# A change to a kernel

A Trainium2 kernel in raw Bass for eight cores. Each change is traced through the code before it is run; then its result is given, and at the end why.

## The inputs

From the reference program:

~~~python
kernel_name = 'mk_adj_resnorm_d1_adj_256_132656'
_drawn_inputs = setup_inputs
def setup_inputs(seed: int = 0):
    np.random.seed(seed)
    _w = jnp.asarray
    def _rec_inputs():
        import jax
        import jax.numpy as jnp
        _gk = jax.random.key(seed)
        x = -0.0005207 + 1.001 * jax.random.normal(jax.random.fold_in(_gk, 1), (8192, 256), jnp.float32)
        _w = (1.0 + jnp.arange(8192, dtype=jnp.float32)) ** -0.5
        _w = _w / _w.mean()
        _pij = jnp.clip(0.000488281 * _w[:, None] * _w[None, :], 0.0, 1.0)
        _a = jax.random.uniform(jax.random.fold_in(_gk, 2), (8192, 8192)) < _pij
        adj = _a.astype(jnp.int32)
        return x, adj
    x, adj = _rec_inputs()
    def _L0_gnn_setup():
        import jax, jax.numpy as jnp
        import numpy as np
        N, IN_DIM, OUT_DIM = (8192, 256, 256)
        NEG_INF = -1000000000.0
        key = jax.random.key(seed)
        k1, k2, k3, k4 = jax.random.split(key, 4)
        X = jax.random.normal(k1, (N, IN_DIM), dtype=jnp.float32)
        A = jax.random.randint(k2, (N, N), 0, 2).astype(jnp.int32)
        W_fc = jax.random.normal(k3, (IN_DIM, OUT_DIM), dtype=jnp.float32) * (1.0 / np.sqrt(IN_DIM))
        b_fc = jnp.zeros((OUT_DIM,), dtype=jnp.float32)
        w_att = jax.random.normal(k4, (2 * OUT_DIM,), dtype=jnp.float32) * (1.0 / np.sqrt(2 * OUT_DIM))
        b_att = jnp.zeros((), dtype=jnp.float32)
        return {'X': X, 'A': A, 'W_fc': W_fc, 'b_fc': b_fc, 'w_att': w_att, 'b_att': b_att}
    _L0_gnn_all = _L0_gnn_setup()
    _L0_gnn_in = {k: v for k, v in _L0_gnn_all.items() if k in ('W_fc', 'b_fc', 'w_att', 'b_att', )}
    del _L0_gnn_all
    return {
        "x": x,
        "adj": adj,
        "L0_gnn_W_fc": _L0_gnn_in["W_fc"],
        "L0_gnn_b_fc": _L0_gnn_in["b_fc"],
        "L0_gnn_w_att": _L0_gnn_in["w_att"],
        "L0_gnn_b_att": _L0_gnn_in["b_att"],
    }
def setup_inputs(seed=0):
    import zlib
    import numpy as np
    out = dict(_drawn_inputs(seed))
    spreads = {'L0_gnn_b_fc': (0.0, 0.1)}
    factors = {}
    for name, (base, spread) in spreads.items():
        noise = np.random.default_rng([zlib.crc32(name.encode()), seed]).standard_normal(out[name].shape)
        drawn = base * np.exp(spread * noise) if base else spread * noise
        out[name] = jnp.asarray(drawn.astype(out[name].dtype))
    for name, factor in factors.items():
        out[name] = (out[name] * factor).astype(out[name].dtype)
    return out
~~~

## The kernel

This version passes the check below. Parts that the changes do not touch are left out, as marked.

~~~python
from contextlib import ExitStack, contextmanager
from math import e as EULER, log
import numpy as np
import concourse.bass as bass
from concourse import mybir
F32 = mybir.dt.float32
F16 = mybir.dt.float16
BF16 = mybir.dt.bfloat16
I32 = mybir.dt.int32
ALU = mybir.AluOpType
ACT = mybir.ActivationFunctionType
AX = mybir.AxisListType
CORES = 8
P = 128
N = 8192
D = 256
KD = D // P
ATT = 2 * KD
WT_COLS = tuple(ATT + k * (D + 1) for k in range(KD + 1))
E1 = D + 1
GS = E1 + 1
ROWS = N // CORES
HALVES = 2
IT = ROWS // HALVES // P
RT = HALVES * IT
HW = IT * P
JT = 4
NB = N // P // JT
NT = NB * JT
CW = JT * HW
XW = JT * D
SIDE = 384
SEG_BLOCKS = (1, 1, 2, 3, 3, 3, 3)
SEGS = len(SEG_BLOCKS)
SEG_START = tuple(sum(SEG_BLOCKS[:s]) for s in range(SEGS + 1))
LAST_BLOCKS = 3
TRANSPOSE_STEP, PROJECT_STEP = 1, 3
RAW, MSK, GR = 5, 6, 4
CHUNKS = [(b, h) for b in range(NB - LAST_BLOCKS) for h in range(HALVES)]
CHUNKS += [(b, h) for h in range(HALVES) for b in range(NB - LAST_BLOCKS, NB)]
NCH = len(CHUNKS)
AT = {c: n for n, c in enumerate(CHUNKS)}
OPENED = {AT[(b, 0)]: b for b in range(NB)}
PARTS = 2
WARM_UP, WARM_ON, WARM_LAST = 23, 24, 24
SOURCE_SLOT, BIAS_SLOT, SUM_SLOT, FOLD_SLOT, GUARD_SLOT = 6, 19, 9, 25, 27
ROW_LOADS_AFTER = 15
CONSTANTS = 12
EPS = 1e-5
NEG_INF = -1.0e9
SCALE = 2.0 ** 10
TINY = 2.0 ** -60
RANGE_MAX, SCORE_MAX, W_MAX, VAR_MAX = 8.0, 1024.0, 2.0, 1.0e30
G_MAX, G_MIN, G_SRC, G_W, G_CONST, G_RANGE, G_ROWS = range(7)
GUARDS = G_ROWS + RT
def segment_of(b):
    return max(s for s in range(SEGS) if SEG_START[s] <= b)
def score_slot(q):
    s = segment_of(q)
    first, slots = AT[(SEG_START[s - 1], 0)], 2 * SEG_BLOCKS[s - 1]
    return first + max(0, slots - 3 - (SEG_START[s + 1] - 1 - q))
def top_slot(s):
    return score_slot(SEG_START[s + 1] - 1)
SPREAD_AT = (None, 1, 3, 6, 12, 18, 24)
SPREAD_BANK = (0, 0, 1, 4, 5, 6, 7)
SPREADS = {n: s for s, n in enumerate(SPREAD_AT) if s}
TOTAL_PIECES = ((6, 0, SIDE - E1), (7, SIDE - E1, 2 * (SIDE - E1)), (5, 2 * (SIDE - E1), D))
SCORED_IN = {n: [q for q in range(1, NB) if score_slot(q) == n] for n in range(NCH)}
TOP_STARTS = {top_slot(s): s for s in range(1, SEGS)}
def build(nc, x_nodes, adjT, WT, W_b, out):
    with ExitStack() as ctx:
        def sb(name, shape, dt=F32):
            return ctx.enter_context(nc.sbuf_tensor(name, shape, dt))
        def sem(name):
            return ctx.enter_context(nc.semaphore(name))
        x_all = sb("x_all", [P, NT, D])
        G = sb("G", [P, GR * JT, 2, GS], F16)
# ... lines 78 to 82 left out
        ZT = sb("ZT", [P, 2, D])
# ... lines 84 to 94 left out
        prior = sb("prior", [P, E1])
        s_dst = sb("s_dst", [P, NT])
        s_src = sb("s_src", [P, RT])
        e = sb("e", [P, NT])
        top_part = sb("top_part", [P, SEGS])
        top = sb("top", [P, SEGS])
        shift = sb("shift", [P, 1])
        above = sb("above", [P, NT])
        euler = sb("euler", [P, JT])
        top_drop = sb("top_drop", [P, SEGS])
        rescale = sb("rescale", [P, SEGS])
        guard = sb("guard", [P, G_ROWS])
        limit = sb("limit", [P, G_ROWS])
        within = sb("within", [P, GUARDS])
        held = sb("held", [P, 1])
        wtop = sb("wtop", [P, 4])
        flag = sb("flag", [P, 1], I32)
# ... lines 112 to 121 left out
        banks = ctx.enter_context(nc.psum_tensor("banks", [P, 8, 512], F32))
# ... lines 123 to 127 left out
        x_in = [sem(f"x_in{b}") for b in range(NB)]
# ... lines 129 to 131 left out
        score_set, src_set = sem("score_set"), sem("src_set")
        top_part_set, diag_set, top_mm, top_set = sem("top_part_set"), sem("diag_set"), sem("top_mm"), sem("top_set")
        shift_set, above_set, drop_set = sem("shift_set"), sem("above_set"), sem("drop_set")
        e_set, rescale_set = sem("e_set"), sem("rescale_set")
        den_hi_set, den_set, hi_set, g_set = sem("den_hi_set"), sem("den_set"), sem("hi_set"), sem("g_set")
        mask0_set, mask_set = sem("mask0_set"), sem("mask_set")
        mm_done, tile_done = sem("mm_done"), sem("tile_done")
        rescaled = [sem("rescaled0"), sem("rescaled1")]
        xsum_set, fold_set, prior_mm, prior_set = sem("xsum_set"), sem("fold_set"), sem("prior_mm"), sem("prior_set")
# ... lines 141 to 143 left out
            def __init__(self, path):
                self.zf_set, self.rden_set = sem(path + "_zf_set"), sem(path + "_rden_set")
                self.zt_mm, self.zt_set, self.y_mm = sem(path + "_zt_mm"), sem(path + "_zt_set"), sem(path + "_y_mm")
                self.y_set, self.stats_set, self.mv_set = sem(path + "_y_set"), sem(path + "_stats_set"), sem(path + "_mv_set")
                self.var_set, self.rstd_set, self.shift_set = sem(path + "_var_set"), sem(path + "_rstd_set"), sem(path + "_shift_set")
                self.out_dve, self.out_act = sem(path + "_out_dve"), sem(path + "_out_act")
        fast, slow = Finish("fast"), Finish("slow")
# ... lines 151 to 154 left out
        def mask_made(n, part=PARTS - 1):
            return mask_set, (n - 1) * PARTS + part + 1
        def raw_there(n):
            return raw_in[n % RAW], 16 * (n // RAW + (n % RAW > 0))
        def mask_part(part):
            return slice(part * CW // PARTS, (part + 1) * CW // PARTS)
        def bank(r):
            return banks[:, r, :]
        def side(r):
            return banks[:, r, SIDE:SIDE + P]
        def g_slot(b):
            return G[:, b % GR * JT:(b % GR + 1) * JT, :, :]
        def block_done(b):
            return AT[(b, 1)] + 1
# ... lines 169 to 175 left out
        def transpose_sums(pe, f, r):
            pe.wait_ge(f.zf_set, r + 1)
            for k in range(KD):
                last = nc.tensor.transpose(bank(r)[:, k * P:(k + 1) * P], Zf[:, r % IT, k * P:(k + 1) * P], ident[:, :])
            last.then_inc(f.zt_mm, 1)
        def transposed(act, f, r):
            act.wait_ge(f.zt_mm, r + 1)
            if r >= 2:
                act.wait_ge(f.y_mm, r - 1)
            nc.scalar.activation(ZT[:, r % 2, :], bank(r)[:, 0:D], ACT.Copy).then_inc(f.zt_set, 1)
        def y_bank(r):
            return bank(r)[:, D:2 * D]
        def project(pe, f, r):
            pe.wait_ge(f.zt_set, r + 1)
            for k in range(KD):
                last = nc.tensor.matmul(y_bank(r), ZT[:, r % 2, k * P:(k + 1) * P], Wsb[:, k, :], start=(k == 0), stop=(k == KD - 1))
            last.then_inc(f.y_mm, 1)
        def reciprocal(dve, f, r):
            dve.wait_ge(f.zf_set, r + 1)
            nc.vector.reciprocal(rden[:, r:r + 1], Zf[:, r % IT, D:E1]).then_inc(f.rden_set, 1)
        def residual(dve, f, r):
            dve.wait_ge(f.y_mm, r + 1)
            dve.wait_ge(f.rden_set, r + 1)
            nc.vector.scalar_tensor_tensor(out=y[:, r, :], in0=y_bank(r), scalar=rden[:, r:r + 1],
                                           in1=xb[:, r, :], op0=ALU.mult, op1=ALU.add).then_inc(f.y_set, 1)
        def moments(dve, f, r):
            dve.wait_ge(f.y_set, r + 1)
            nc.vector.bn_stats(stats[:, r, :], y[:, r, :]).then_inc(f.stats_set, 1)
        def deviation(dve, f, r):
            dve.wait_ge(f.stats_set, r + 1)
            nc.vector.bn_aggr(mv[:, r, :], stats[:, r, :]).then_inc(f.mv_set, 1)
        def end_of(dve, f, r):
            residual(dve, f, r)
            moments(dve, f, r)
            deviation(dve, f, r)
        def inverse_deviation(pool, f, r):
            pool.wait_ge(f.mv_set, r + 1)
            nc.gpsimd.tensor_scalar(var[:, r:r + 1], mv[:, r, 1:2], EPS, None, ALU.add).then_inc(f.var_set, 1)
            pool.wait_ge(f.var_set, r + 1)
            nc.gpsimd.tensor_tensor(rstd[:, r:r + 1], var[:, r:r + 1], mhalf[:, :], ALU.pow).then_inc(f.rstd_set, 1)
        def on_act(r):
            return IT <= r < RT - 1
        def mean_shift(pool, f, r):
            pool.wait_ge(f.rstd_set, r + 1)
            nc.gpsimd.tensor_scalar(shift_out[:, r:r + 1], mv[:, r, 0:1], rstd[:, r:r + 1], -1.0, ALU.mult, ALU.mult)\
              .then_inc(f.shift_set, 1)
        def normalise_act(act, f, r):
            act.wait_ge(f.shift_set, r - IT + 1)
            nc.scalar.activation(y[:, r, :], y[:, r, :], ACT.Identity, bias=shift_out[:, r:r + 1],
                                 scale=rstd[:, r:r + 1]).then_inc(f.out_act, 1)
        def normalise_dve(dve, f, r):
            dve.wait_ge(f.rstd_set, r + 1)
            nc.vector.tensor_scalar(y[:, r, :], y[:, r, :], mv[:, r, 0:1], rstd[:, r:r + 1],
                                    ALU.subtract, ALU.mult).then_inc(f.out_dve, 1)
        def store(sp, f, r0, r1, done):
            on_dve = sum(not on_act(r) for r in range(r1))
            if any(not on_act(r) for r in range(r0, r1)):
                sp.wait_ge(f.out_dve, on_dve)
            if r1 > on_dve and any(on_act(r) for r in range(r0, r1)):
                sp.wait_ge(f.out_act, r1 - on_dve)
            sp.dma_start(out[:, r0 * D:r1 * D], y[:, r0:r1, :].rearrange("p r d -> p (r d)")).then_inc(done, 16)
        block = ctx.enter_context(nc.Block())
        @contextmanager
        def general_path(engine, ahead, name):
            again = engine.value_load(flag[0:1, 0:1], min_val=0, max_val=1)
            engine.br_cond(again == 0, name, block.end_bb).branch_hint(ahead)
            with nc.body(name, valid_engines=[engine.engine]):
                yield
                engine.br(block.end_bb)
        @block.sync
        def _(sp):
            ahead = sp.mark_branch_hint_location()
            def load_nodes(q):
                sp.dma_start(x_all[:, q * JT:(q + 1) * JT, :], x_nodes[q].rearrange("p (t d) -> p t d", t=JT))\
                  .then_inc(x_in[q], 16)
            for k, (c0, c1) in enumerate(((0, WT_COLS[1]), (WT_COLS[1], WT_COLS[2]))):
                sp.dma_start(att_WT[:, c0:c1], WT[:, c0:c1]).then_inc(wt_in[k], 16)
            for n, (b, h) in enumerate(CHUNKS):
                if n:
                    for q in SCORED_IN[n]:
                        load_nodes(q)
                if n == RAW:
                    sp.wait_ge(mask0_set, JT)
                elif n > RAW:
                    sp.wait_ge(*mask_made(n - RAW))
                if n == 0:
                    for part in range(2):
                        at = slice(part * CW // 2, (part + 1) * CW // 2)
                        sp.dma_start(raw[:, 0, at], adjT[b, h, :, at]).then_inc(raw0_in[part], 16)
                    for q in SCORED_IN[0]:
                        load_nodes(q)
                else:
                    sp.dma_start(raw[:, n % RAW, :], adjT[b, h]).then_inc(raw_in[n % RAW], 16)
                if n == ROW_LOADS_AFTER:
                    sp.dma_start(row_consts[:, :], W_b).then_inc(consts_in, 16)
            store(sp, fast, 0, IT, stored)
            store(sp, fast, IT, RT - 2, stored)
            store(sp, fast, RT - 2, RT - 1, stored)
            store(sp, fast, RT - 1, RT, stored)
            sp.wait_ge(flag_set, 1)
            sp.wait_ge(stored, 16 * 4)
            with general_path(sp, ahead, "general_sp"):
                for h in range(HALVES):
                    for step in range(2 * NB):
                        n = 2 * NB * h + step
                        if n >= 2:
                            sp.wait_ge(gen_raw_used, n - 1)
                        sp.dma_start(raw[:, n % 2, :], adjT[step % NB, h]).then_inc(gen_raw_in[n % 2], 16)
                store(sp, slow, 0, RT, gen_stored)
                sp.wait_ge(gen_stored, 16)
        @block.gpsimd
        def _(pool):
            ahead = pool.mark_branch_hint_location()
            nc.gpsimd.memset(ones[:, :], 1.0).then_inc(const_set, 1)
            nc.gpsimd.memset(ident[:, :], 0.0).then_inc(const_set, 1)
            pool.wait_ge(const_set, 2)
            nc.gpsimd.affine_select(out=ident[:, :], in_=ident[:, :], compare_op=ALU.not_equal, fill=1.0,
                                    base=0, pattern=[[-1, P]], channel_multiplier=1).then_inc(ident_set, 1)
            nc.gpsimd.memset(step_bias[:, :], -100.0).then_inc(const_set, 1)
            nc.gpsimd.memset(euler[:, :], EULER).then_inc(const_set, 1)
            nc.gpsimd.memset(mhalf[:, :], -0.5).then_inc(const_set, 1)
            nc.gpsimd.memset(prior[:, D:E1], N * TINY).then_inc(const_set, 1)
            for column, bound in ((G_MAX, SCORE_MAX), (G_MIN, SCORE_MAX), (G_SRC, SCORE_MAX),
                                  (G_W, W_MAX), (G_CONST, SCORE_MAX), (G_RANGE, RANGE_MAX)):
                nc.gpsimd.memset(limit[:, column:column + 1], bound).then_inc(const_set, 1)
            pool.wait_ge(const_set, CONSTANTS)
            for s in range(1, SEGS):
                pool.wait_ge(drop_set, s)
                nc.gpsimd.tensor_tensor(rescale[:, s:s + 1], euler[:, 0:1], top_drop[:, s:s + 1], ALU.pow)\
                  .then_inc(rescale_set, 1)
                pool.wait_ge(above_set, s)
                for b in range(SEG_START[s], SEG_START[s + 1]):
                    of_block = slice(b * JT, (b + 1) * JT)
                    nc.gpsimd.tensor_tensor(e[:, of_block], euler[:, :], above[:, of_block], ALU.pow).then_inc(e_set, 1)
            for r in range(RT):
                inverse_deviation(pool, fast, r)
                if on_act(r):
                    mean_shift(pool, fast, r)
            pool.wait_ge(flag_set, 1)
            with general_path(pool, ahead, "general_pool"):
                for h in range(HALVES):
                    pool.wait_ge(gen_top_set, h + 1)
                    nc.gpsimd.partition_all_reduce(gen_peak, gen_top, P, bass.bass_isa.ReduceOp.max).then_inc(gen_max, 1)
                    for r in range(h * IT, (h + 1) * IT):
                        inverse_deviation(pool, slow, r)
# ... lines 321 to 323 left out
        def _(act):
            ahead = act.mark_branch_hint_location()
            def exponentials():
                act.wait_ge(shift_set, 1)
                nc.scalar.activation(e[:, 0:JT], s_dst[:, 0:JT], ACT.Exp, bias=shift[:, 0:1]).then_inc(e_set, 1)
            def high(b):
                act.wait_ge(x_in[b], 16)
                act.wait_ge(e_set, b + 1)
                if b >= GR:
                    act.wait_ge(mm_done, block_done(b - GR))
                for t in range(JT):
                    j = b * JT + t
                    nc.scalar.activation(g_slot(b)[:, t, 0, 0:D], x_all[:, j, :], ACT.Copy, scale=e[:, j:j + 1])\
                      .then_inc(hi_set, 1)
            def rescale_high(s):
                act.wait_ge(rescale_set, s)
                act.wait_ge(mm_done, block_done(SEG_START[s] - 1))
                for r in range(IT, RT):
                    nc.scalar.activation(bank(r)[:, 0:E1], bank(r)[:, 0:E1], ACT.Copy, scale=rescale[:, s:s + 1])\
                      .then_inc(rescaled[1], 1)
            def to_mask(n):
                act.wait_ge(*raw_there(n))
                if n >= MSK:
                    act.wait_ge(mm_done, n - MSK + 1)
                for part in range(PARTS):
                    at = mask_part(part)
                    nc.scalar.activation(mask[:, n % MSK, at], raw[:, n % RAW, at], ACT.Sigmoid, bias=step_bias[:, 0:1],
                                         scale=200.0).then_inc(mask_set, 1)
            act.dma_start(x_all[:, 0:JT, :], x_nodes[0].rearrange("p (t d) -> p t d", t=JT)).then_inc(x_in[0], 16)
            act.wait_ge(const_set, CONSTANTS)
            nc.scalar.activation(warm[:, :], step_bias[:, :], ACT.Exp)
            exponentials()
            high(0)
            for n, (b, h) in enumerate(CHUNKS):
                if n:
                    to_mask(n)
                if n in OPENED and b and b in SEG_START:
                    rescale_high(segment_of(b))
                if n + 1 in OPENED:
                    high(OPENED[n + 1])
                if n == NCH - 2:
                    for r in range(2):
                        transposed(act, fast, r)
            for r in range(2, RT):
                transposed(act, fast, r)
            for r in range(IT, RT - 1):
                normalise_act(act, fast, r)
            act.wait_ge(flag_set, 1)
            with general_path(act, ahead, "general_act"):
                for n in range(HALVES * NB):
                    act.wait_ge(gen_diff, n + 1)
                    if n:
                        act.wait_ge(gen_mm, n)
                    nc.scalar.activation(gen_probs, gen_diffs, ACT.Exp).then_inc(gen_p, 1)
                    if n % NB == NB - 1:
# ... lines 379 to 385 left out
        def _(dve):
            ahead = dve.mark_branch_hint_location()
            def scores(q):
                dve.wait_ge(x_in[q], 16)
                if q:
                    dve.wait_ge(wvec_set, 1)
# ... lines 392 to 401 left out
            def start_top(s):
                dve.wait_ge(score_set, SEG_START[s + 1] * JT)
                nc.vector.tensor_reduce(top_part[:, s:s + 1], s_dst[:, 0:SEG_START[s + 1] * JT], AX.X, ALU.max).then_inc(top_part_set, 1)
                dve.wait_ge(top_part_set, s + 1)
                if s:
                    dve.wait_ge(top_mm, s)
                else:
                    dve.wait_ge(ident_set, 1)
                nc.vector.tensor_scalar(diag[:, :], ident[:, :], top_part[:, s:s + 1], None, ALU.mult).then_inc(diag_set, 1)
            def finish_top(s):
                dve.wait_ge(top_mm, s + 1)
                nc.vector.tensor_reduce(top[:, s:s + 1], side(SPREAD_BANK[s]), AX.X, ALU.max).then_inc(top_set, 1)
                dve.wait_ge(top_set, s + 1)
                if s == 0:
                    nc.vector.tensor_scalar(shift[:, 0:1], top[:, 0:1], -1.0, log(SCALE), ALU.mult, ALU.add).then_inc(shift_set, 1)
                    return
                tiles = slice(SEG_START[s] * JT, SEG_START[s + 1] * JT)
                nc.vector.tensor_tensor(top_drop[:, s:s + 1], top[:, s - 1:s], top[:, s:s + 1], ALU.subtract).then_inc(drop_set, 1)
                nc.vector.tensor_scalar(above[:, tiles], s_dst[:, tiles], top[:, s:s + 1], log(SCALE), ALU.subtract, ALU.add)\
                  .then_inc(above_set, 1)
            def low(b):
                g, tiles = g_slot(b), slice(b * JT, (b + 1) * JT)
                dve.wait_ge(e_set, b + 1)
                if b >= GR:
                    dve.wait_ge(mm_done, block_done(b - GR))
                nc.vector.tensor_copy(g[:, :, 0, D], e[:, tiles]).then_inc(den_hi_set, 1)
                dve.wait_ge(den_hi_set, b + 1)
                nc.vector.tensor_tensor(g[:, :, 1, D], e[:, tiles], g[:, :, 0, D], ALU.subtract).then_inc(den_set, 1)
                for t in range(JT):
                    j = b * JT + t
                    dve.wait_ge(hi_set, j + 1)
                    nc.vector.scalar_tensor_tensor(out=g[:, t, 1, 0:D], in0=x_all[:, j, :], scalar=e[:, j:j + 1],
                                                   in1=g[:, t, 0, 0:D], op0=ALU.mult, op1=ALU.subtract).then_inc(g_set, 1)
            def rescale_low(s):
                dve.wait_ge(rescale_set, s)
                dve.wait_ge(mm_done, AT[(SEG_START[s] - 1, 0)] + 1)
                for r in range(IT):
                    nc.vector.tensor_scalar(bank(r)[:, 0:E1], bank(r)[:, 0:E1], rescale[:, s:s + 1], None, ALU.mult)\
                      .then_inc(rescaled[0], 1)
            def source_score(r):
                if r == 0:
                    dve.wait_ge(wvec_set, 2)
                if r >= 2:
                    dve.wait_ge(src_set, r - 1)
                nc.vector.tensor_tensor_reduce(out=junk_src[:, r % 2, :], in0=x_all[:, r, :], in1=ws[:, 0:D], scale=1.0,
                                               scalar=0.0, op0=ALU.mult, op1=ALU.add,
                                               accum_out=s_src[:, r:r + 1]).then_inc(src_set, 1)
            def add_block(q):
                if q == 1:
                    first = x_all[:, 0:JT, :]
                else:
                    dve.wait_ge(xsum_set, q - 1)
                    first = xsum[:, :, :]
                nc.vector.tensor_tensor(xsum[:, :, :], first, x_all[:, q * JT:(q + 1) * JT, :], ALU.add).then_inc(xsum_set, 1)
            def fold():
                dve.wait_ge(xsum_set, NB - 1)
                nc.vector.tensor_tensor(xsum[:, 0:2, :], xsum[:, 0:2, :], xsum[:, 2:4, :], ALU.add).then_inc(xsum_set, 1)
                dve.wait_ge(xsum_set, NB)
                nc.vector.tensor_tensor(xsum[:, 0, :], xsum[:, 0, :], xsum[:, 1, :], ALU.add).then_inc(fold_set, 1)
            def keep_prior():
                dve.wait_ge(prior_mm, 1)
                for r, c0, c1 in TOTAL_PIECES:
                    nc.vector.tensor_scalar(prior[:, c0:c1], bank(r)[:, E1:E1 + c1 - c0], TINY, None, ALU.mult).then_inc(prior_set, 1)
            def guard_parts():
                dve.wait_ge(top_set, SEGS)
                nc.vector.tensor_copy(guard[:, G_MAX:G_MAX + 1], top[:, SEGS - 1:SEGS]).then_inc(guard_set, 1)
                nc.vector.tensor_reduce(guard[:, G_MIN:G_MIN + 1], s_dst[:, :], AX.X, ALU.min, negate=True).then_inc(guard_set, 1)
                dve.wait_ge(src_set, RT)
                nc.vector.tensor_reduce(guard[:, G_SRC:G_SRC + 1], s_src[:, :], AX.X, ALU.max,
                                        apply_absolute_value=True).then_inc(guard_set, 1)
                dve.wait_ge(consts_in, 16)
                nc.vector.tensor_reduce(guard[:, G_W:G_W + 1], row_consts[:, 0:KD * D], AX.X,
                                        ALU.max, apply_absolute_value=True).then_inc(guard_set, 1)
                for c, value in enumerate((wd[:, D:D + 1], ws[:, D:D + 1], batt)):
                    nc.vector.tensor_copy(wtop[:, c:c + 1], value).then_inc(checked, 1)
                dve.wait_ge(checked, 3)
                nc.vector.tensor_reduce(guard[:, G_CONST:G_CONST + 1], wtop[:, 0:3], AX.X, ALU.max,
                                        apply_absolute_value=True).then_inc(guard_set, 1)
                dve.wait_ge(guard_set, 5)
                nc.vector.tensor_tensor(guard[:, G_RANGE:G_RANGE + 1], guard[:, G_MAX:G_MAX + 1], guard[:, G_MIN:G_MIN + 1],
                                        ALU.add).then_inc(guard_set, 1)
                dve.wait_ge(guard_set, 6)
                nc.vector.tensor_tensor(within[:, 0:G_ROWS], guard[:, 0:G_ROWS], limit[:, 0:G_ROWS], ALU.is_le).then_inc(checked, 1)
            def rows_held():
                dve.wait_ge(fast.mv_set, RT)
                nc.vector.tensor_scalar(within[:, G_ROWS:GUARDS], mv[:, :, 1], VAR_MAX, None, ALU.is_le).then_inc(checked, 1)
                dve.wait_ge(checked, 5)
                nc.vector.tensor_reduce(held[:, :], within[:, :], AX.X, ALU.min).then_inc(held_set, 1)
            def raise_flag():
                dve.wait_ge(held_mm, 1)
                nc.vector.tensor_scalar(flag[:, :], bank(0)[:, 0:1], P - 0.5, None, ALU.is_ge).then_inc(flag_set, 1)
            def sums(r):
                dve.wait_ge(tile_done, r + 1)
                if r >= IT:
                    dve.wait_ge(fast.zt_mm, r - IT + 1)
                    dve.wait_ge(fast.rden_set, r - IT + 1)
                nc.vector.tensor_tensor(Zf[:, r % IT, 0:E1], prior[:, :], bank(r)[:, 0:E1], ALU.add).then_inc(fast.zf_set, 1)
# ... lines 499 to 514 left out
            for n, (b, h) in enumerate(CHUNKS):
# ... lines 516 to 530 left out
                if 0 <= n - BIAS_SLOT < RT:
                    r = n - BIAS_SLOT
                    nc.vector.tensor_tensor(xb[:, r, :], x_all[:, r, :], bx, ALU.add).then_inc(xb_set, 1)
                if 1 <= n - SUM_SLOT < NB:
                    add_block(n - SUM_SLOT)
                if n == GUARD_SLOT:
                    guard_parts()
                if n == FOLD_SLOT:
                    fold()
                if n == FOLD_SLOT + 2:
                    keep_prior()
            dve.wait_ge(prior_set, len(TOTAL_PIECES))
            dve.wait_ge(const_set, CONSTANTS)
            for r in range(IT):
                sums(r)
                reciprocal(dve, fast, r)
            dve.wait_ge(xb_set, RT)
            for r in range(IT):
                end_of(dve, fast, r)
                if r:
                    normalise_dve(dve, fast, r - 1)
            for r in range(IT, RT):
                sums(r)
                reciprocal(dve, fast, r)
                if r == IT:
                    normalise_dve(dve, fast, IT - 1)
                if r >= IT + 2:
                    end_of(dve, fast, r - 2)
            end_of(dve, fast, RT - 2)
            end_of(dve, fast, RT - 1)
            rows_held()
            normalise_dve(dve, fast, RT - 1)
            raise_flag()
            dve.wait_ge(flag_set, 1)
            with general_path(dve, ahead, "general_dve"):
                done = [0]
                def step(instruction):
                    done[0] += 1
                    instruction.then_inc(gen_step, 1)
                    dve.wait_ge(gen_step, done[0])
                def tile(ap, t):
                    return ap[:, t * HW:(t + 1) * HW]
                step(nc.vector.tensor_scalar(s_src[:, :], s_src[:, :], ws[:, D:D + 1], None, ALU.add))
                step(nc.vector.tensor_scalar(s_dst[:, :], s_dst[:, :], wd[:, D:D + 1], None, ALU.add))
                for h in range(HALVES):
# ... lines 576 to 610 left out
                    for r in range(h * IT, (h + 1) * IT):
                        step(nc.vector.tensor_copy(Zf[:, r % IT, 0:D], bank(r % IT)[:, 0:D]))
                        nc.vector.tensor_copy(Zf[:, r % IT, D:E1], bank(IT + r % IT)[:, 0:1]).then_inc(slow.zf_set, 1)
                        reciprocal(dve, slow, r)
                    for r in range(h * IT, (h + 1) * IT):
# ... lines 616 to 619 left out
        def _(pe):
            ahead = pe.mark_branch_hint_location()
            def warm_up(count):
                for _ in range(count):
                    nc.tensor.matmul(bank(5)[:, 0:P], warm16[:, :], warm16[:, :], start=True, stop=True)
            def broadcast_top(s):
                pe.wait_ge(diag_set, s + 1)
                nc.tensor.matmul(side(SPREAD_BANK[s]), ones[:, :], diag[:, :], start=(s == 0), stop=True, skip_group_check=True).then_inc(top_mm, 1)
            def total_nodes():
                pe.wait_ge(fold_set, 1)
                pe.wait_ge(rescaled[1], IT * (SEGS - 1))
                for r, c0, c1 in TOTAL_PIECES:
                    last = nc.tensor.matmul(bank(r)[:, E1:E1 + c1 - c0], ones[:, :], xsum[:, 0, c0:c1], start=False, stop=True, skip_group_check=True)
                last.then_inc(prior_mm, 1)
# ... lines 634 to 648 left out
            def products(n):
                b, h = CHUNKS[n]
                s = segment_of(b)
                opens, last_block = b == SEG_START[s], b == NB - 1
                if n == 1:
                    pe.wait_ge(wvec_set, 2)
                if n - 1 in SPREADS:
                    pe.wait_ge(top_set, SPREADS[n - 1] + 1)
                if n == AT[(NB - LAST_BLOCKS, HALVES - 1)]:
                    pe.wait_ge(prior_set, len(TOTAL_PIECES))
                if h == 0:
                    pe.wait_ge(den_set, b + 1)
                pairs = [(t, i) for t in range(JT) for i in range(IT)]
                if last_block:
                    half = JT // 2
                    pairs = [(t, i) for t in range(half) for i in range(IT)] + [(t, i) for i in range(IT) for t in range(half, JT)]
                for t, i in pairs:
                    if h == 0 and (i == 0 or last_block):
                        pe.wait_ge(g_set, b * JT + t + 1)
                    if i == 0 and t % (JT // PARTS) == 0:
                        pe.wait_ge(*mask_made(n, t * PARTS // JT))
                    if opens and s and t == 0:
                        pe.wait_ge(rescaled[h], IT * (s - 1) + i + 1)
                    for part in range(2):
                        last = product(n, t, i, part)
                    if last_block and t == JT - 1:
                        last.then_inc(tile_done, 1)
                        if h == HALVES - 1:
                            between_tiles(i)
                    if n >= NCH - LAST_BLOCKS and i == IT - 1 and not last_block:
                        between_chunks(JT * (n - (NCH - LAST_BLOCKS)) + t)
                if not last_block:
                    last.then_inc(mm_done, 1)
            def between_chunks(step):
                if step == 0:
                    pe.wait_ge(consts_in, 16)
                if 0 <= step - PROJECT_STEP < IT:
                    project(pe, fast, step - PROJECT_STEP)
                if 0 <= step - TRANSPOSE_STEP < IT:
                    transpose_sums(pe, fast, step - TRANSPOSE_STEP)
            def between_tiles(i):
                if i >= 1:
                    transpose_sums(pe, fast, IT + i - 1)
                if i >= 2:
                    project(pe, fast, IT + i - 2)
# ... lines 694 to 707 left out
            for n in range(1, NCH):
                if n in SPREADS:
                    broadcast_top(SPREADS[n])
                if n == FOLD_SLOT + 2:
                    total_nodes()
                products(n)
            transpose_sums(pe, fast, RT - 1)
            for r in range(RT - 2, RT):
                project(pe, fast, r)
            pe.wait_ge(held_set, 1)
            nc.tensor.matmul(bank(0)[:, 0:1], ones[:, :], held[:, :], start=True, stop=True).then_inc(held_mm, 1)
            pe.wait_ge(flag_set, 1)
            with general_path(pe, ahead, "general_pe"):
                for h in range(HALVES):
                    pe.wait_ge(gen_diag_set, h + 1)
                    if h:
                        pe.wait_ge(slow.y_set, IT)
                    nc.tensor.matmul(bank(7), ones[:, :], gen_diag, start=True, stop=True).then_inc(gen_src_mm, 1)
                    for b in range(NB):
                        n = NB * h + b
# ... lines 728 to 742 left out
def kernel(**inputs):
# ... lines 744 to 747 left out
    W = np.ascontiguousarray(inputs["L0_gnn_W_fc"])
    b_fc = np.asarray(inputs["L0_gnn_b_fc"])
    w_att = np.asarray(inputs["L0_gnn_w_att"])
    WT = np.concatenate([W.T.reshape(KD, P, D), b_fc.reshape(KD, P, 1)], axis=2)
# ... lines 752 to 770 left out
    args = [nc.dram_tensor(f"in_{k}", per_core[0][k].shape, mybir.dt.from_np(per_core[0][k].dtype),
                           kind="ExternalInput").ap() for k in names]
    out = nc.dram_tensor("out", (P, RT * D), F32, kind="ExternalOutput").ap()
# ... lines 774 to 778 left out
~~~

## The check

Each version is built for the chip and then run in the instruction-level simulator with its race detector on. The run must end, and the outputs must be finite and agree with the reference within bounds. A version can fail by a data race, a semaphore race, a deadlock, NaN or inf, wrong values, a read of memory that it has not written, or a refusal by the build. The simulator fills memory that was never written with NaN and refuses most reads of bytes that still belong to an earlier tile.

## Change 1, to the kernel above

~~~diff
--- before.py
+++ after.py
@@ -30,10 +30,10 @@
 CW = JT * HW
 XW = JT * D
 SIDE = 384
-SEG_BLOCKS = (1, 1, 2, 3, 3, 3, 3)
+SEG_BLOCKS = (1, 1, 2, 3, 3, 2, 2, 2)
 SEGS = len(SEG_BLOCKS)
 SEG_START = tuple(sum(SEG_BLOCKS[:s]) for s in range(SEGS + 1))
-LAST_BLOCKS = 3
+LAST_BLOCKS = 2
 TRANSPOSE_STEP, PROJECT_STEP = 1, 3
 RAW, MSK, GR = 5, 6, 4
 CHUNKS = [(b, h) for b in range(NB - LAST_BLOCKS) for h in range(HALVES)]
@@ -41,10 +41,12 @@
 NCH = len(CHUNKS)
 AT = {c: n for n, c in enumerate(CHUNKS)}
 OPENED = {AT[(b, 0)]: b for b in range(NB)}
+SECOND_OPENED = {AT[(SEG_START[s], 1)]: s for s in range(1, SEGS)}
 PARTS = 2
 WARM_UP, WARM_ON, WARM_LAST = 23, 24, 24
-SOURCE_SLOT, BIAS_SLOT, SUM_SLOT, FOLD_SLOT, GUARD_SLOT = 6, 19, 9, 25, 27
-ROW_LOADS_AFTER = 15
+SOURCE_SLOT, BIAS_SLOT, FOLD_SLOT, GUARD_SLOT = 6, 12, 28, 29
+ADD_AT = (None,) + tuple(min(q + 8, 20) for q in range(1, 11)) + (20, 22, 23, 27, 28)
+ROW_LOADS_AFTER = 6
 CONSTANTS = 12
 EPS = 1e-5
 NEG_INF = -1.0e9
@@ -55,18 +57,15 @@
 GUARDS = G_ROWS + RT
 def segment_of(b):
     return max(s for s in range(SEGS) if SEG_START[s] <= b)
-def score_slot(q):
-    s = segment_of(q)
-    first, slots = AT[(SEG_START[s - 1], 0)], 2 * SEG_BLOCKS[s - 1]
-    return first + max(0, slots - 3 - (SEG_START[s + 1] - 1 - q))
-def top_slot(s):
-    return score_slot(SEG_START[s + 1] - 1)
-SPREAD_AT = (None, 1, 3, 6, 12, 18, 24)
-SPREAD_BANK = (0, 0, 1, 4, 5, 6, 7)
+SCORE_AT = (None, 0, 2, 2, 4, 4, 5, 9, 10, 11, 16, 17, 19, 20, 24, 25)
+LOAD_AT = SCORE_AT[:NB - 2] + (25, 26)
+SPREAD_AT = (None, 1, 3, 6, 12, 18, 21, 26)
+SPREAD_BANK = (0, 0, 1, 4, 5, 6, 3, 7)
 SPREADS = {n: s for s, n in enumerate(SPREAD_AT) if s}
-TOTAL_PIECES = ((6, 0, SIDE - E1), (7, SIDE - E1, 2 * (SIDE - E1)), (5, 2 * (SIDE - E1), D))
-SCORED_IN = {n: [q for q in range(1, NB) if score_slot(q) == n] for n in range(NCH)}
-TOP_STARTS = {top_slot(s): s for s in range(1, SEGS)}
+TOTAL_PIECES = ((4, 0, SIDE - E1), (5, SIDE - E1, 2 * (SIDE - E1)), (6, 2 * (SIDE - E1), D))
+SCORED_IN = {n: [q for q in range(1, NB) if SCORE_AT[q] == n] for n in range(NCH)}
+LOADED_AT = {n: [q for q in range(1, NB) if LOAD_AT[q] == n] for n in range(NCH)}
+TOP_STARTS = {SCORE_AT[SEG_START[s + 1] - 1]: s for s in range(1, SEGS)}
 def build(nc, x_nodes, adjT, WT, W_b, out):
     with ExitStack() as ctx:
         def sb(name, shape, dt=F32):
@@ -95,14 +94,12 @@
         prior = sb("prior", [P, E1])
         s_dst = sb("s_dst", [P, NT])
         s_src = sb("s_src", [P, RT])
-        e = sb("e", [P, NT])
+        e = sb("e", [P, NT + SEGS - 1])
         top_part = sb("top_part", [P, SEGS])
         top = sb("top", [P, SEGS])
         shift = sb("shift", [P, 1])
-        above = sb("above", [P, NT])
-        euler = sb("euler", [P, JT])
-        top_drop = sb("top_drop", [P, SEGS])
-        rescale = sb("rescale", [P, SEGS])
+        above = sb("above", [P, NT + SEGS - 1])
+        euler = sb("euler", [P, JT + 1])
         guard = sb("guard", [P, G_ROWS])
         limit = sb("limit", [P, G_ROWS])
         within = sb("within", [P, GUARDS])
@@ -132,7 +129,7 @@
         score_set, src_set = sem("score_set"), sem("src_set")
         top_part_set, diag_set, top_mm, top_set = sem("top_part_set"), sem("diag_set"), sem("top_mm"), sem("top_set")
         shift_set, above_set, drop_set = sem("shift_set"), sem("above_set"), sem("drop_set")
-        e_set, rescale_set = sem("e_set"), sem("rescale_set")
+        e_set = sem("e_set")
         den_hi_set, den_set, hi_set, g_set = sem("den_hi_set"), sem("den_set"), sem("hi_set"), sem("g_set")
         mask0_set, mask_set = sem("mask0_set"), sem("mask_set")
         mm_done, tile_done = sem("mm_done"), sem("tile_done")
@@ -162,6 +159,12 @@
             return banks[:, r, :]
         def side(r):
             return banks[:, r, SIDE:SIDE + P]
+        def e_cols(b):
+            first = b * JT + segment_of(b)
+            return slice(first, first + JT)
+        def rescale(s):
+            first = e_cols(SEG_START[s]).start - 1
+            return slice(first, first + 1)
         def g_slot(b):
             return G[:, b % GR * JT:(b % GR + 1) * JT, :, :]
         def block_done(b):
@@ -214,7 +217,7 @@
             pool.wait_ge(f.var_set, r + 1)
             nc.gpsimd.tensor_tensor(rstd[:, r:r + 1], var[:, r:r + 1], mhalf[:, :], ALU.pow).then_inc(f.rstd_set, 1)
         def on_act(r):
-            return IT <= r < RT - 1
+            return IT <= r < RT - 2
         def mean_shift(pool, f, r):
             pool.wait_ge(f.rstd_set, r + 1)
             nc.gpsimd.tensor_scalar(shift_out[:, r:r + 1], mv[:, r, 0:1], rstd[:, r:r + 1], -1.0, ALU.mult, ALU.mult)\
@@ -236,8 +239,7 @@
             sp.dma_start(out[:, r0 * D:r1 * D], y[:, r0:r1, :].rearrange("p r d -> p (r d)")).then_inc(done, 16)
         block = ctx.enter_context(nc.Block())
         @contextmanager
-        def general_path(engine, ahead, name):
-            again = engine.value_load(flag[0:1, 0:1], min_val=0, max_val=1)
+        def general_path(engine, ahead, name, again):
             engine.br_cond(again == 0, name, block.end_bb).branch_hint(ahead)
             with nc.body(name, valid_engines=[engine.engine]):
                 yield
@@ -250,9 +252,10 @@
                   .then_inc(x_in[q], 16)
             for k, (c0, c1) in enumerate(((0, WT_COLS[1]), (WT_COLS[1], WT_COLS[2]))):
                 sp.dma_start(att_WT[:, c0:c1], WT[:, c0:c1]).then_inc(wt_in[k], 16)
+            load_nodes(0)
             for n, (b, h) in enumerate(CHUNKS):
                 if n:
-                    for q in SCORED_IN[n]:
+                    for q in LOADED_AT[n]:
                         load_nodes(q)
                 if n == RAW:
                     sp.wait_ge(mask0_set, JT)
@@ -262,7 +265,7 @@
                     for part in range(2):
                         at = slice(part * CW // 2, (part + 1) * CW // 2)
                         sp.dma_start(raw[:, 0, at], adjT[b, h, :, at]).then_inc(raw0_in[part], 16)
-                    for q in SCORED_IN[0]:
+                    for q in LOADED_AT[0]:
                         load_nodes(q)
                 else:
                     sp.dma_start(raw[:, n % RAW, :], adjT[b, h]).then_inc(raw_in[n % RAW], 16)
@@ -273,8 +276,9 @@
             store(sp, fast, RT - 2, RT - 1, stored)
             store(sp, fast, RT - 1, RT, stored)
             sp.wait_ge(flag_set, 1)
+            again = sp.value_load(flag[0:1, 0:1], min_val=0, max_val=1)
             sp.wait_ge(stored, 16 * 4)
-            with general_path(sp, ahead, "general_sp"):
+            with general_path(sp, ahead, "general_sp", again):
                 for h in range(HALVES):
                     for step in range(2 * NB):
                         n = 2 * NB * h + step
@@ -301,18 +305,18 @@
             pool.wait_ge(const_set, CONSTANTS)
             for s in range(1, SEGS):
                 pool.wait_ge(drop_set, s)
-                nc.gpsimd.tensor_tensor(rescale[:, s:s + 1], euler[:, 0:1], top_drop[:, s:s + 1], ALU.pow)\
-                  .then_inc(rescale_set, 1)
                 pool.wait_ge(above_set, s)
                 for b in range(SEG_START[s], SEG_START[s + 1]):
-                    of_block = slice(b * JT, (b + 1) * JT)
-                    nc.gpsimd.tensor_tensor(e[:, of_block], euler[:, :], above[:, of_block], ALU.pow).then_inc(e_set, 1)
+                    with_factor = b == SEG_START[s]
+                    cols = slice(e_cols(b).start - with_factor, e_cols(b).stop)
+                    nc.gpsimd.tensor_tensor(e[:, cols], euler[:, 0:JT + with_factor], above[:, cols], ALU.pow).then_inc(e_set, 1)
             for r in range(RT):
                 inverse_deviation(pool, fast, r)
                 if on_act(r):
                     mean_shift(pool, fast, r)
             pool.wait_ge(flag_set, 1)
-            with general_path(pool, ahead, "general_pool"):
+            again = pool.value_load(flag[0:1, 0:1], min_val=0, max_val=1)
+            with general_path(pool, ahead, "general_pool", again):
                 for h in range(HALVES):
                     pool.wait_ge(gen_top_set, h + 1)
                     nc.gpsimd.partition_all_reduce(gen_peak, gen_top, P, bass.bass_isa.ReduceOp.max).then_inc(gen_max, 1)
@@ -332,14 +336,14 @@
                 if b >= GR:
                     act.wait_ge(mm_done, block_done(b - GR))
                 for t in range(JT):
-                    j = b * JT + t
-                    nc.scalar.activation(g_slot(b)[:, t, 0, 0:D], x_all[:, j, :], ACT.Copy, scale=e[:, j:j + 1])\
+                    at = e_cols(b).start + t
+                    nc.scalar.activation(g_slot(b)[:, t, 0, 0:D], x_all[:, b * JT + t, :], ACT.Copy, scale=e[:, at:at + 1])\
                       .then_inc(hi_set, 1)
             def rescale_high(s):
-                act.wait_ge(rescale_set, s)
+                act.wait_ge(e_set, SEG_START[s] + 1)
                 act.wait_ge(mm_done, block_done(SEG_START[s] - 1))
                 for r in range(IT, RT):
-                    nc.scalar.activation(bank(r)[:, 0:E1], bank(r)[:, 0:E1], ACT.Copy, scale=rescale[:, s:s + 1])\
+                    nc.scalar.activation(bank(r)[:, 0:E1], bank(r)[:, 0:E1], ACT.Copy, scale=e[:, rescale(s)])\
                       .then_inc(rescaled[1], 1)
             def to_mask(n):
                 act.wait_ge(*raw_there(n))
@@ -349,7 +353,6 @@
                     at = mask_part(part)
                     nc.scalar.activation(mask[:, n % MSK, at], raw[:, n % RAW, at], ACT.Sigmoid, bias=step_bias[:, 0:1],
                                          scale=200.0).then_inc(mask_set, 1)
-            act.dma_start(x_all[:, 0:JT, :], x_nodes[0].rearrange("p (t d) -> p t d", t=JT)).then_inc(x_in[0], 16)
             act.wait_ge(const_set, CONSTANTS)
             nc.scalar.activation(warm[:, :], step_bias[:, :], ACT.Exp)
             exponentials()
@@ -357,8 +360,8 @@
             for n, (b, h) in enumerate(CHUNKS):
                 if n:
                     to_mask(n)
-                if n in OPENED and b and b in SEG_START:
-                    rescale_high(segment_of(b))
+                if n + 1 in SECOND_OPENED:
+                    rescale_high(SECOND_OPENED[n + 1])
                 if n + 1 in OPENED:
                     high(OPENED[n + 1])
                 if n == NCH - 2:
@@ -366,10 +369,12 @@
                         transposed(act, fast, r)
             for r in range(2, RT):
                 transposed(act, fast, r)
-            for r in range(IT, RT - 1):
-                normalise_act(act, fast, r)
+            for r in range(IT, RT):
+                if on_act(r):
+                    normalise_act(act, fast, r)
             act.wait_ge(flag_set, 1)
-            with general_path(act, ahead, "general_act"):
+            again = act.value_load(flag[0:1, 0:1], min_val=0, max_val=1)
+            with general_path(act, ahead, "general_act", again):
                 for n in range(HALVES * NB):
                     act.wait_ge(gen_diff, n + 1)
                     if n:
@@ -416,27 +421,28 @@
                     nc.vector.tensor_scalar(shift[:, 0:1], top[:, 0:1], -1.0, log(SCALE), ALU.mult, ALU.add).then_inc(shift_set, 1)
                     return
                 tiles = slice(SEG_START[s] * JT, SEG_START[s + 1] * JT)
-                nc.vector.tensor_tensor(top_drop[:, s:s + 1], top[:, s - 1:s], top[:, s:s + 1], ALU.subtract).then_inc(drop_set, 1)
-                nc.vector.tensor_scalar(above[:, tiles], s_dst[:, tiles], top[:, s:s + 1], log(SCALE), ALU.subtract, ALU.add)\
+                weights = slice(e_cols(SEG_START[s]).start, e_cols(SEG_START[s + 1] - 1).stop)
+                nc.vector.tensor_tensor(above[:, rescale(s)], top[:, s - 1:s], top[:, s:s + 1], ALU.subtract).then_inc(drop_set, 1)
+                nc.vector.tensor_scalar(above[:, weights], s_dst[:, tiles], top[:, s:s + 1], log(SCALE), ALU.subtract, ALU.add)\
                   .then_inc(above_set, 1)
             def low(b):
-                g, tiles = g_slot(b), slice(b * JT, (b + 1) * JT)
+                g = g_slot(b)
                 dve.wait_ge(e_set, b + 1)
                 if b >= GR:
                     dve.wait_ge(mm_done, block_done(b - GR))
-                nc.vector.tensor_copy(g[:, :, 0, D], e[:, tiles]).then_inc(den_hi_set, 1)
+                nc.vector.tensor_copy(g[:, :, 0, D], e[:, e_cols(b)]).then_inc(den_hi_set, 1)
                 dve.wait_ge(den_hi_set, b + 1)
-                nc.vector.tensor_tensor(g[:, :, 1, D], e[:, tiles], g[:, :, 0, D], ALU.subtract).then_inc(den_set, 1)
+                nc.vector.tensor_tensor(g[:, :, 1, D], e[:, e_cols(b)], g[:, :, 0, D], ALU.subtract).then_inc(den_set, 1)
                 for t in range(JT):
-                    j = b * JT + t
+                    j, at = b * JT + t, e_cols(b).start + t
                     dve.wait_ge(hi_set, j + 1)
-                    nc.vector.scalar_tensor_tensor(out=g[:, t, 1, 0:D], in0=x_all[:, j, :], scalar=e[:, j:j + 1],
+                    nc.vector.scalar_tensor_tensor(out=g[:, t, 1, 0:D], in0=x_all[:, j, :], scalar=e[:, at:at + 1],
                                                    in1=g[:, t, 0, 0:D], op0=ALU.mult, op1=ALU.subtract).then_inc(g_set, 1)
             def rescale_low(s):
-                dve.wait_ge(rescale_set, s)
+                dve.wait_ge(e_set, SEG_START[s] + 1)
                 dve.wait_ge(mm_done, AT[(SEG_START[s] - 1, 0)] + 1)
                 for r in range(IT):
-                    nc.vector.tensor_scalar(bank(r)[:, 0:E1], bank(r)[:, 0:E1], rescale[:, s:s + 1], None, ALU.mult)\
+                    nc.vector.tensor_scalar(bank(r)[:, 0:E1], bank(r)[:, 0:E1], e[:, rescale(s)], None, ALU.mult)\
                       .then_inc(rescaled[0], 1)
             def source_score(r):
                 if r == 0:
@@ -531,21 +537,22 @@
                 if 0 <= n - BIAS_SLOT < RT:
                     r = n - BIAS_SLOT
                     nc.vector.tensor_tensor(xb[:, r, :], x_all[:, r, :], bx, ALU.add).then_inc(xb_set, 1)
-                if 1 <= n - SUM_SLOT < NB:
-                    add_block(n - SUM_SLOT)
+                for q in range(1, NB):
+                    if ADD_AT[q] == n:
+                        add_block(q)
+                if n == FOLD_SLOT:
+                    fold()
+                if n == FOLD_SLOT + 1:
+                    keep_prior()
                 if n == GUARD_SLOT:
                     guard_parts()
-                if n == FOLD_SLOT:
-                    fold()
-                if n == FOLD_SLOT + 2:
-                    keep_prior()
             dve.wait_ge(prior_set, len(TOTAL_PIECES))
             dve.wait_ge(const_set, CONSTANTS)
             for r in range(IT):
                 sums(r)
                 reciprocal(dve, fast, r)
             dve.wait_ge(xb_set, RT)
-            for r in range(IT):
+            for r in range(IT - 1):
                 end_of(dve, fast, r)
                 if r:
                     normalise_dve(dve, fast, r - 1)
@@ -553,16 +560,21 @@
                 sums(r)
                 reciprocal(dve, fast, r)
                 if r == IT:
+                    end_of(dve, fast, IT - 1)
+                    normalise_dve(dve, fast, IT - 2)
+                elif r == IT + 1:
                     normalise_dve(dve, fast, IT - 1)
-                if r >= IT + 2:
+                else:
                     end_of(dve, fast, r - 2)
             end_of(dve, fast, RT - 2)
             end_of(dve, fast, RT - 1)
+            normalise_dve(dve, fast, RT - 2)
             rows_held()
             normalise_dve(dve, fast, RT - 1)
             raise_flag()
             dve.wait_ge(flag_set, 1)
-            with general_path(dve, ahead, "general_dve"):
+            again = dve.value_load(flag[0:1, 0:1], min_val=0, max_val=1)
+            with general_path(dve, ahead, "general_dve", again):
                 done = [0]
                 def step(instruction):
                     done[0] += 1
@@ -627,7 +639,7 @@
                 nc.tensor.matmul(side(SPREAD_BANK[s]), ones[:, :], diag[:, :], start=(s == 0), stop=True, skip_group_check=True).then_inc(top_mm, 1)
             def total_nodes():
                 pe.wait_ge(fold_set, 1)
-                pe.wait_ge(rescaled[1], IT * (SEGS - 1))
+                pe.wait_ge(rescaled[1], IT * (SEGS - 2))
                 for r, c0, c1 in TOTAL_PIECES:
                     last = nc.tensor.matmul(bank(r)[:, E1:E1 + c1 - c0], ones[:, :], xsum[:, 0, c0:c1], start=False, stop=True, skip_group_check=True)
                 last.then_inc(prior_mm, 1)
@@ -675,18 +687,20 @@
                         last.then_inc(tile_done, 1)
                         if h == HALVES - 1:
                             between_tiles(i)
-                    if n >= NCH - LAST_BLOCKS and i == IT - 1 and not last_block:
-                        between_chunks(JT * (n - (NCH - LAST_BLOCKS)) + t)
+                    if n >= NCH - LAST_BLOCKS and i == IT - 1 and t < JT // (1 + last_block):
+                        between_steps(JT * (n - (NCH - LAST_BLOCKS)) + t)
                 if not last_block:
                     last.then_inc(mm_done, 1)
-            def between_chunks(step):
+            def between_steps(step):
                 if step == 0:
                     pe.wait_ge(consts_in, 16)
-                if 0 <= step - PROJECT_STEP < IT:
-                    project(pe, fast, step - PROJECT_STEP)
                 if 0 <= step - TRANSPOSE_STEP < IT:
                     transpose_sums(pe, fast, step - TRANSPOSE_STEP)
+                if 0 <= step - PROJECT_STEP < IT - 1:
+                    project(pe, fast, step - PROJECT_STEP)
             def between_tiles(i):
+                if i == 0:
+                    project(pe, fast, IT - 1)
                 if i >= 1:
                     transpose_sums(pe, fast, IT + i - 1)
                 if i >= 2:
@@ -708,7 +722,7 @@
             for n in range(1, NCH):
                 if n in SPREADS:
                     broadcast_top(SPREADS[n])
-                if n == FOLD_SLOT + 2:
+                if n == FOLD_SLOT + 1:
                     total_nodes()
                 products(n)
             transpose_sums(pe, fast, RT - 1)
@@ -717,7 +731,8 @@
             pe.wait_ge(held_set, 1)
             nc.tensor.matmul(bank(0)[:, 0:1], ones[:, :], held[:, :], start=True, stop=True).then_inc(held_mm, 1)
             pe.wait_ge(flag_set, 1)
-            with general_path(pe, ahead, "general_pe"):
+            again = pe.value_load(flag[0:1, 0:1], min_val=0, max_val=1)
+            with general_path(pe, ahead, "general_pe", again):
                 for h in range(HALVES):
                     pe.wait_ge(gen_diag_set, h + 1)
                     if h:
~~~

### Trace

1. The diff, in order.
   - `SEG_BLOCKS` goes to eight segments and `LAST_BLOCKS` to 2; this moves `CHUNKS`, `AT`, `OPENED`.
   - `SECOND_OPENED` is new; the slot constants move; `ADD_AT`, `SCORE_AT`, `LOAD_AT` are tables; `SPREAD_AT`, `SPREAD_BANK`, `TOTAL_PIECES` (now banks 4, 5, 6) change.
   - `e` and `above` gain SEGS-1 columns for the rescale factors; `top_drop`, `rescale`, `rescale_set` go; `euler` widens by one.
   - `on_act` stops at RT-2; `value_load` moves out of `general_path`; SP loads node block 0.
   - Pool raises factor and first block in one `pow`; `rescale_high` keys on `SECOND_OPENED`; `high`, `low` and both rescales index through `e_cols`.
   - DVE's fold, prior, guard and tail order move; `total_nodes` waits `IT * (SEGS - 2)` and runs at slot FOLD_SLOT+1.
   - PE's transposes and projections move to `between_steps`.

2. Numbers. NB=16, JT=4, NT=64, IT=4, RT=8. `SEG_BLOCKS` sums to 16; `SEG_START`=(0,1,2,4,7,10,12,14,16); SEGS=8. Blocks 0..13 fill chunks 0..27. Then (14,0)=28, (15,0)=29, (14,1)=30, (15,1)=31. `SECOND_OPENED`={3:1, 5:2, 9:3, 15:4, 21:5, 25:6, 30:7}.

3. Do the columns of `e` collide? `e_cols(0)`=0..3, `rescale(1)`=4, `e_cols(1)`=5..8, `rescale(2)`=9. For s=7, block 14 starts at 56+7=63, so `rescale(7)`=62, while block 13 ends at 52+6+3=61. Block 15 is 67..70, and the width is 64+7=71. In `above`, DVE writes the factor column with `drop_set` and the weights with `above_set`; Pool waits for both, then does five columns against the five-wide `euler`. `e_set` still rises once a block, so `SEG_START[s] + 1` covers the factor. Both waits on `rescale_set` go with its increment. These are SBUF operands, legal on Pool.

4. Can scoring wait on a load that never comes? `LOAD_AT[14]`=25 lies behind `SCORE_AT[14]`=24. SP reaches that load after slot 24's `mask_made(19)`, which needs about `mm_done` 14; block 15 needs `mask_made(20)`. Neither depends on scores 14 or 15, so DVE merely stalls. Adds: q=13 at slot 23 (scored 20), q=14 at 27 (24), q=15 at 28 (25), then `fold` in slot 28 after that add. `xb` now starts at slot 12; `row_consts` is loaded after slot 6, and any DVE wait on it there is in the left-out lines.

5. Do the spreads meet product banks? s=6 is broadcast into bank 3 before `products(21)`, which uses banks 4..7; `products(22)` waits `top_set` 7. `rescale_low(5)` ended earlier, since `products(20)` waited for `rescaled[0]`. s=7 goes into bank 7 before `products(26)`, on banks 0..3; `products(27)` waits `top_set` 8. `rescale_high(6)` was awaited in `products(25)`, and `rescale_high(7)` waits `mm_done` 28. All are ordered.

6. Does the new finish cycle? At chunk 30, t=1,2,3 transpose r=0,1,2 and t=3 projects r=0. At chunk 31, step 4 transposes 3 and projects 1; step 5 projects 2; `between_tiles(0)` projects 3. ACT does `transposed(0)` and `transposed(1)` before `to_mask(31)`; they need only `zt_mm` 2, reached in chunk 30. `transposed(2)` needs `y_mm` 1, from step 3. DVE's `end_of(0..2)` needs `y_mm` 3, from step 5, before `sums(4)` wants `tile_done` 5. `end_of(3)` needs `y_mm` 4, from `between_tiles(0)`. No cycle.

7. Stores: rows 4 and 5 are on ACT. `store(4,6)` waits `out_act` 2; `store(6,7)` waits `out_dve` 5. DVE normalises 0,1,2,3,6,7, so 5 means row 6. The earlier `value_load` follows `flag_set` on each engine. The slow normalise is left out.

8. Is `total_nodes` ordered against every rescale of its banks? It runs on PE before `products(29)`, with `pe.wait_ge(rescaled[1], IT * (SEGS - 2))` = 24, covering s=1..6. It writes columns from 257 on of banks 4, 5, 6. `rescale_high(7)` is called by ACT at n=29 (30 is in `SECOND_OPENED`); it reads and writes columns 0..256 of banks 4..7.

9. What does ACT wait for before `rescale_high(7)`? `act.wait_ge(e_set, 15)` and `act.wait_ge(mm_done, 28)`; ahead of that, `to_mask(29)` wants `mm_done` 24 and `high(15)` wants `e_set` 16 and `mm_done` 24. Count 28 comes from `products(27)`, before PE's `total_nodes`. `e_set` 16 descends from `top_set` 8, which `products(27)` also awaited. Nothing holds ACT until `prior_mm` or `prior_set`.

10. Is the reverse order closed? PE's waits just before `total_nodes` are mask 28, `rescaled[0]`, `den_set`, `g_set`, `fold_set` and 24 on `rescaled[1]`; the increments 25..28 of s=7 are awaited only in `products(30)`. `fold_set` may follow `high(15)`, but that stands before `rescale_high(7)` on ACT, so it does not cover the rescale. PE may therefore write bank 4, 5 or 6 while ACT reads and writes it.

11. The bytes are disjoint, 0..256 against 257 onward. Does that save it? The Trainium skill's page "PSUM — Partial Sum Buffer" says two engines on the same bank and quadrant at once collide even at disjoint columns, and asks for semaphores by bank. The outputs of both span all 128 partitions, so every quadrant is shared. `keep_prior` adds a second pair: DVE reads banks 4, 5, 6 after `prior_mm`, also unordered with ACT's rescale. `products(30)` waits `prior_set`, which guards PE only. In the earlier version 24 was `IT * (SEGS - 1)`, all rescales; here one of seven is left outside.

12. Weighing: columns, loads, spreads, stores and finish hold. The one fault is banks 4..6 between ACT's last rescale and PE's `total_nodes`, then DVE's `keep_prior`. No printed wait orders them in either direction, and no unseen line lies on those paths in ACT. Values would come out right on a schedule without overlap, so the forecast is a race report for a PSUM bank conflict. The remaining doubt is whether the detector counts disjoint columns of a bank.

Verdict before the run: it fails with a data race (chance of passing: 27 in 100).

### Result

The version failed with a data race.

~~~text
PsumBankConflict: PSUM bank conflict (core 0): PE WRITE(banks) and the earlier Activation WRITE(banks) both use PSUM bank 4, partitions 0-31, and nothing orders them: the earlier instruction is Activation instruction #149 and engine PE is only synchronized with Activation instructions through #146.
Prior Instruction I-684 : ACT Activation wait:S[mm_done]>=28 out=[dt.float32@banks_set+2048:[[4096, 128], [1, 257]]] in=[dt.float32@banks_set+2048:[[4096, 128], [1, 257]], 0, dt.float32@e_set+62:[[71, 128], [1, 1]], 0] func=ActivationFunctionType.Copy  update:S[rescaled1]++1
Current Instruction I-4675 :  PE Matmult wait:S[rescaled1]>=24 out=[dt.float32@banks_set+2305:[[4096, 128], [1, 127]]] in=[dt.float32@xsum_set:[[1024, 128], [1, 127]], dt.float32@ones_set:[[128, 128], [1, 128]]] start_tensor_calc=False stop_tensor_calc=True tile_size=(128, 128) tile_position=(0, 0) 
~~~

## Trying a fix

Step 10 found it: `e_set+62` with `mm_done` 28 is `rescale_high(7)` on bank 4; the Matmult at 2305 (4*512+257) is `total_nodes`, waiting only for `rescaled1` 24. All 28 rescales must precede it; waiting there also orders `keep_prior` through `prior_mm`.

~~~diff
--- before.py
+++ after.py
@@ -640,5 +640,5 @@
             def total_nodes():
                 pe.wait_ge(fold_set, 1)
-                pe.wait_ge(rescaled[1], IT * (SEGS - 2))
+                pe.wait_ge(rescaled[1], IT * (SEGS - 1))
                 for r, c0, c1 in TOTAL_PIECES:
                     last = nc.tensor.matmul(bank(r)[:, E1:E1 + c1 - c0], ones[:, :], xsum[:, 0, c0:c1], start=False, stop=True, skip_group_check=True)
~~~

Count 28 puts ACT's last rescale before the writes of PE and the reads of DVE in banks 4 to 6. ACT reaches it on `mm_done` 28 from `products(27)`, `e_set` 16 and mask 29, none of which needs `prior_mm` or `products(29)`, so no cycle appears in the printed lines. The remaining risk is a fault hidden in the finish or in left-out DVE lines. Chance of passing: 88 in 100.

The patched version passed the check.

The run confirms that count 28 clears the reported conflict and that no cycle or hidden fault shows; the patched version was not run on a chip. The patch cures the fault. It gives up PE's overlap with the last rescale, one line of the change. "All 28 rescales must precede it" is too strong: 27 cover banks 4 to 6, the 28th being bank 7, and waiting in ACT for `prior_set` could give the opposite order.

## Why change 1 failed

The rule that decides the case is that two engines need an order by bank and quadrant, whatever the columns; it comes from the PSUM page named in step 11. Before the change, `IT * (SEGS - 1)` made PE wait for every rescale. A chip would be harmed if the accesses overlap: the page reports status 1004 and mostly dropped ACT writes.

The trace in hindsight. The forecast was right. Steps 8 to 11 decided it: the short count, ACT's unhindered path and the shared bank at disjoint columns. The message settles step 12's doubt, "whether the detector counts disjoint columns of a bank": it does. The second pair of step 11, `keep_prior` reading against ACT's rescale, was not reported; the patched version orders it too, because DVE waits for `prior_mm` and PE raises that only after the rescales. Step 4 left a `row_consts` wait to left-out lines, and step 7 the slow normalise.

To carry over. When a change adds a rescale of PSUM banks, or moves another matmul into those banks, recount the wait against all rescales of the banks that the matmul writes. For each such rescale left out, look for an order by bank in the other direction, even where the columns are disjoint.
